# First full version of the GNN edge-attention, scatter-add and layer-norm kernel: setup phase, looped group pipeline and final normalisation, with hand-written semaphores

A Trainium2 kernel in raw Bass, reviewed for correctness before it was run.

## The reference

~~~python
import numpy as np
import jax
import jax.numpy as jnp
def _softmax(x, axis=-1):
    return jax.nn.softmax(x, axis=axis)
def _gelu(x):
    return jax.nn.gelu(x, approximate=True)
def _silu(x):
    return jax.nn.silu(x)
def _sigmoid(x):
    return jax.nn.sigmoid(x)
def _layernorm(x, axis=-1, eps=1e-05):
    m = jnp.mean(x, axis=axis, keepdims=True)
    v = jnp.var(x, axis=axis, keepdims=True)
    return (x - m) / jnp.sqrt(v + eps)
def _scatter_add(tgt, idx, src, axis=0):
    return tgt.at[idx].add(src)
def _segment_sum(src, seg, n):
    return jax.ops.segment_sum(src, seg, n)
kernel_name = 'mk_gnn_resnorm_d1_gnn_r8_5393a1'
def setup_inputs(seed: int=0):
    np.random.seed(seed)
    _w = jnp.asarray
    def _rec_inputs():
        import jax
        import jax.numpy as jnp
        _gk = jax.random.key(seed)
        x = -0.000202 + 1 * jax.random.normal(jax.random.fold_in(_gk, 1), (6250, 128), jnp.float32)
        _s = jax.random.randint(jax.random.fold_in(_gk, 2), (100000,), 0, 6250, jnp.int32)
        _d = jax.random.randint(jax.random.fold_in(_gk, 3), (100000,), 0, 6250, jnp.int32)
        _loop = jnp.arange(6250, dtype=jnp.int32)
        src = jnp.concatenate([_s, _d, _loop])
        dst = jnp.concatenate([_d, _s, _loop])
        _o = jnp.argsort(dst, stable=True)
        src = src[_o]
        dst = dst[_o]
        edge_attr_32 = 0.000196303 + 1.00016 * jax.random.normal(jax.random.fold_in(_gk, 12), (206250, 32), jnp.float32)
        edge_attr_32_n2 = 0.000196303 + 1.00016 * jax.random.normal(jax.random.fold_in(_gk, 13), (206250, 32), jnp.float32)
        edge_weight = jax.random.uniform(jax.random.fold_in(_gk, 14), (206250,), jnp.float32, 0.0, 0.999999)
        return (x, src, dst, edge_attr_32, edge_attr_32_n2, edge_weight)
    x, src, dst, edge_attr_32, edge_attr_32_n2, edge_weight = _rec_inputs()
    def _L0_gnn_setup():
        import jax, jax.numpy as jnp
        import numpy as np
        N_NODES = 6250
        N_EDGES = 100000
        D = 128
        D_RAD = 32
        D_SPH = 32
        NUM_HEADS = 8
        HEAD_DIM = D // NUM_HEADS
        AVG_NUM_NEIGHBORS = 16.0
        key = jax.random.key(seed)
        ks = jax.random.split(key, 17)
        s = lambda fan_in: 1.0 / np.sqrt(fan_in)
        return {'node_feats': jax.random.normal(ks[0], (N_NODES, D), jnp.float32), 'edge_feats': jax.random.normal(ks[1], (N_EDGES, D_RAD), jnp.float32), 'chi_scalar': jax.random.normal(ks[2], (N_EDGES, D_SPH), jnp.float32), 'cutoffs': jax.random.uniform(ks[3], (N_EDGES,), jnp.float32), 'senders': jax.random.randint(ks[4], (N_EDGES,), 0, N_NODES, jnp.int32), 'receivers': jax.random.randint(ks[5], (N_EDGES,), 0, N_NODES, jnp.int32), 'rad_W1': jax.random.normal(ks[6], (D_RAD, D), jnp.float32) * s(D_RAD), 'rad_b1': jnp.zeros((D,), jnp.float32), 'rad_W2': jax.random.normal(ks[7], (D, D), jnp.float32) * s(D), 'rad_b2': jnp.zeros((D,), jnp.float32), 'sph_W1': jax.random.normal(ks[8], (D_SPH, D), jnp.float32) * s(D_SPH), 'sph_b1': jnp.zeros((D,), jnp.float32), 'sph_W2': jax.random.normal(ks[9], (D, D), jnp.float32) * s(D), 'sph_b2': jnp.zeros((D,), jnp.float32), 'Wq': jax.random.normal(ks[10], (D, D), jnp.float32) * s(D), 'Wk': jax.random.normal(ks[11], (D, D), jnp.float32) * s(D), 'Wv': jax.random.normal(ks[12], (D, D), jnp.float32) * s(D)}
    _L0_gnn_all = _L0_gnn_setup()
    _L0_gnn_in = {k: v for k, v in _L0_gnn_all.items() if k in ('rad_W1', 'rad_b1', 'rad_W2', 'rad_b2', 'sph_W1', 'sph_b1', 'sph_W2', 'sph_b2', 'Wq', 'Wk', 'Wv')}
    del _L0_gnn_all
    return {'x': x, 'src': src, 'dst': dst, 'edge_attr_32': edge_attr_32, 'edge_attr_32_n2': edge_attr_32_n2, 'edge_weight': edge_weight, 'L0_gnn_rad_W1': _L0_gnn_in['rad_W1'], 'L0_gnn_rad_b1': _L0_gnn_in['rad_b1'], 'L0_gnn_rad_W2': _L0_gnn_in['rad_W2'], 'L0_gnn_rad_b2': _L0_gnn_in['rad_b2'], 'L0_gnn_sph_W1': _L0_gnn_in['sph_W1'], 'L0_gnn_sph_b1': _L0_gnn_in['sph_b1'], 'L0_gnn_sph_W2': _L0_gnn_in['sph_W2'], 'L0_gnn_sph_b2': _L0_gnn_in['sph_b2'], 'L0_gnn_Wq': _L0_gnn_in['Wq'], 'L0_gnn_Wk': _L0_gnn_in['Wk'], 'L0_gnn_Wv': _L0_gnn_in['Wv']}
def reference(x, src, dst, edge_attr_32, edge_attr_32_n2, edge_weight, L0_gnn_rad_W1, L0_gnn_rad_b1, L0_gnn_rad_W2, L0_gnn_rad_b2, L0_gnn_sph_W1, L0_gnn_sph_b1, L0_gnn_sph_W2, L0_gnn_sph_b2, L0_gnn_Wq, L0_gnn_Wk, L0_gnn_Wv):
    import jax
    import jax.numpy as jnp
    def _L0_gnn_ref(node_feats, edge_feats, chi_scalar, cutoffs, senders, receivers, rad_W1, rad_b1, rad_W2, rad_b2, sph_W1, sph_b1, sph_W2, sph_b2, Wq, Wk, Wv):
        import jax, jax.numpy as jnp
        import numpy as np
        N_NODES = 6250
        N_EDGES = 100000
        D = 128
        D_RAD = 32
        D_SPH = 32
        NUM_HEADS = 8
        HEAD_DIM = D // NUM_HEADS
        AVG_NUM_NEIGHBORS = 16.0
        n_nodes = node_feats.shape[0]
        w_ij = jax.nn.silu(edge_feats @ rad_W1 + rad_b1) @ rad_W2 + rad_b2
        w_ij = w_ij + (jax.nn.silu(chi_scalar @ sph_W1 + sph_b1) @ sph_W2 + sph_b2)
        w_ij = w_ij.reshape(-1, NUM_HEADS, HEAD_DIM)
        q_i = (node_feats @ Wq).reshape(-1, NUM_HEADS, HEAD_DIM)[receivers]
        k_j = (node_feats @ Wk).reshape(-1, NUM_HEADS, HEAD_DIM)[senders]
        alpha = (q_i * w_ij * k_j).sum(axis=-1) / jnp.sqrt(jnp.float32(HEAD_DIM))
        alpha = alpha * cutoffs[:, None]
        v_j = (node_feats @ Wv)[senders].reshape(-1, NUM_HEADS, HEAD_DIM)
        out = jax.ops.segment_sum(alpha[..., None] * v_j, receivers, num_segments=n_nodes) / AVG_NUM_NEIGHBORS
        return out.reshape(-1, NUM_HEADS * HEAD_DIM)
    x = _layernorm(x + _L0_gnn_ref(x, edge_attr_32, edge_attr_32_n2, edge_weight, src, dst, L0_gnn_rad_W1, L0_gnn_rad_b1, L0_gnn_rad_W2, L0_gnn_rad_b2, L0_gnn_sph_W1, L0_gnn_sph_b1, L0_gnn_sph_W2, L0_gnn_sph_b2, L0_gnn_Wq, L0_gnn_Wk, L0_gnn_Wv), axis=-1)
    return x
_drawn_inputs = setup_inputs
def setup_inputs(seed=0):
    import zlib
    import numpy as np
    out = dict(_drawn_inputs(seed))
    spreads = {'L0_gnn_rad_b1': (0.0, 0.646),
     'L0_gnn_rad_b2': (0.0, 0.392),
     'L0_gnn_sph_b1': (0.0, 0.578),
     'L0_gnn_sph_b2': (0.0, 0.361)}
    factors = {}
    for name, (base, spread) in spreads.items():
        noise = np.random.default_rng([zlib.crc32(name.encode()), seed]).standard_normal(out[name].shape)
        drawn = base * np.exp(spread * noise) if base else spread * noise
        out[name] = jnp.asarray(drawn.astype(out[name].dtype))
    for name, factor in factors.items():
        out[name] = (out[name] * factor).astype(out[name].dtype)
    return out
~~~

## The kernel

A first version; none has passed the check yet.

The kernel projects nodes into a K/V table and a three-part bf16 Q table in DRAM, then streams the dst-sorted edges in groups of 512. Each group gathers K and V by source, selects Q by a one-hot matmul over a 32-node window, runs both radial MLPs on the tensor engine, forms the per-head messages and scatters them with a second one-hot matmul into a transposed SBUF accumulator. A runtime pass count falls back to sweeping every window if a group spans more than 32 nodes. A last phase transposes the accumulator, adds the residual and applies layer norm.

~~~python
import concourse.bass as bass
from concourse import mybir
from contextlib import ExitStack
D = 128
H = 8
HD = 16
R = 32
G = 512
TG = G // 128
W = 32
NPART = 3
WP = W * NPART
def sizes(n_nodes, n_edges):
    ng = -(-n_edges // G)
    ng += ng % 2
    nc_ = -(-n_nodes // 128)
    nw = -(-n_nodes // W)
    nq = -(-(max(nw * W, n_nodes + W)) // 128) * 128
    return ng, nc_, nw, nq
def gnn_program(nc, x, xT, srcT, dstT, dstB, dst0, cutT, ef, w1, b1, w2r, w2s, b2r, b2s, wq, wk, wv, cst, out):
    f32 = mybir.dt.float32
    bf16 = mybir.dt.bfloat16
    i32 = mybir.dt.int32
    ALU = mybir.AluOpType
    ACT = mybir.ActivationFunctionType
    AX = mybir.AxisListType
    N = x.shape[0]
    NG = dst0.shape[0]
    T = NG * TG
    NC = -(-N // 128)
    NW = -(-N // W)
    NQ = -(-(max(NW * W, N + W)) // 128) * 128
    NF = N // 128
    TAIL = N - NF * 128
    KS, ES, DS, QS, HS = 6, 3, 4, 4, 2
    kvtab = nc.dram_tensor("kvtab", [NC * 128, 2 * D], f32, kind="Internal").ap()
    qtab = nc.dram_tensor("qtab", [NQ, NPART * D], bf16, kind="Internal").ap()
    ctx = ExitStack()
    with ctx:
        def sb(name, shape, dt):
            return ctx.enter_context(nc.sbuf_tensor(name, shape, dt))
        def sem(name):
            return nc.alloc_semaphore(name)
        sp, pool, act, dve, pe = nc.sync, nc.gpsimd, nc.scalar, nc.vector, nc.tensor
        bank = [ctx.enter_context(nc.psum_tensor(f"bank{i}", [128, 512], f32)) for i in range(8)]
        HB = bank[0:3]
        WB = bank[3:5]
        QB = bank[5:7]
        SB = bank[7]
        accT = sb("accT", [128, NQ], f32)
        srcS = sb("srcS", [128, T], i32)
        cutS = sb("cutS", [128, T], f32)
        rel = sb("rel", [128, T], f32)
        base = sb("base", [128, NG], f32)
        basep = sb("basep", [WP, NG], f32)
        basei = sb("basei", [1, NG], i32)
        npass = sb("npass", [1, 1], i32)
        cS = sb("cS", [128, 1 + W + 3 + 128], f32)
        pidx = cS[0:WP, 0:1]
        iota = cS[:, 1:1 + W]
        pmask = cS[0:3, 1 + W:4 + W]
        ident = cS[:, 4 + W:4 + W + 128]
        W1 = sb("W1", [128, D], f32)
        W2r = sb("W2r", [D, D], f32)
        W2s = sb("W2s", [D, D], f32)
        WA = sb("WA", [D, 3 * D], f32)
        B1 = sb("B1", [D, 2], f32)
        b2p = sb("b2p", [3, 512], bf16)
        ones3 = sb("ones3", [3, 128], bf16)
        ones = sb("ones", [128, 128], f32)
        eps = sb("eps", [128, 1], f32)
        def load_tables(dma_in):
            dma_in(srcS[:, :], srcT)
            dma_in(cutS[:, :], cutT)
            dma_in(cS[:, :], cst)
            dma_in(W2r[:, :], w2r)
            dma_in(W2s[:, :], w2s)
            dma_in(B1[:, :], b1)
            dma_in(W1[:, :], w1)
        with ExitStack() as pre:
            def psb(name, shape, dt):
                return pre.enter_context(nc.sbuf_tensor(name, shape, dt))
            xTs = psb("xTs", [128, NC * 128], f32)
            dsti = psb("dsti", [128, T], i32)
            dstf = psb("dstf", [128, T], f32)
            d0i = psb("d0i", [128, NG], i32)
            d0f = psb("d0f", [128, NG], f32)
            mm = psb("mm", [128, 8], f32)
            b2w = psb("b2w", [3, 4 * D], f32)
            b2t = psb("b2t", [3, 3 * D], bf16)
            kvs = psb("kvs", [128, 4, 2, 2 * D], f32)
            qr = psb("qr", [128, 2, 2, 4 * D], f32)
            qs = psb("qs", [128, 2, 4, NPART, D], bf16)
            zq = psb("zq", [128, NPART * D], bf16)
            s_in = sem("s_in")
            s_xt = sem("s_xt")
            s_wa = sem("s_wa")
            s_set = sem("s_set")
            s_d = sem("s_d")
            s_bad = sem("s_bad")
            s_badp = sem("s_badp")
            s_kvp = sem("s_kvp")
            s_kvc = sem("s_kvc")
            s_qp = sem("s_qp")
            s_qv = sem("s_qv")
            s_qc = sem("s_qc")
            s_kvo = [sem(f"s_kvo{i}") for i in range(4)]
            s_qo = [sem(f"s_qo{i}") for i in range(2)]
            s_zo = sem("s_zo")
            s_b2 = sem("s_b2")
            s_z = sem("s_z")
            NK = -(-NC // 2)
            NQB = -(-NC // 4)
            n_in = [0]
            def dma_in(o, i):
                sp.dma_start(o, i).then_inc(s_in, 16)
                n_in[0] += 16
            for o, i in ((WA[:, 0:D], wk), (WA[:, D:2 * D], wv), (WA[:, 2 * D:3 * D], wq)):
                sp.dma_start(o, i).then_inc(s_wa, 16)
            XC = 1024
            nx = 0
            for c in range(0, N, XC):
                e = min(N, c + XC)
                sp.dma_start(xTs[:, c:e], xT[:, c:e]).then_inc(s_xt, 16)
                nx += 16
            dma_in(dsti[:, :], dstT)
            dma_in(d0i[:, :], dst0.rearrange("(a n) -> a n", a=1).broadcast_to([128, NG]))
            dma_in(b2w[:, 0:D], b2r.rearrange("(a n) -> a n", a=1).broadcast_to([3, D]))
            dma_in(b2w[:, D:2 * D], b2s.rearrange("(a n) -> a n", a=1).broadcast_to([3, D]))
            load_tables(dma_in)
            pool.memset(xTs[:, N:NC * 128], 0.0).then_inc(s_set, 1)
            pool.memset(accT[:, :], 0.0).then_inc(s_set, 1)
            pool.memset(ones[:, :], 1.0).then_inc(s_set, 1)
            pool.memset(ones3[:, :], 1.0).then_inc(s_set, 1)
            pool.memset(eps[:, :], 1e-5).then_inc(s_set, 1)
            pool.memset(zq[:, :], 0.0).then_inc(s_z, 1)
            pe.wait_ge(s_wa, 48)
            pe.wait_ge(s_xt, nx)
            pe.wait_ge(s_set, 5)
            for c in range(NC):
                lhs = xTs[:, c * 128:(c + 1) * 128]
                b, j = c // 2, c % 2
                if j == 0 and b >= 3:
                    pe.wait_ge(s_kvc, b - 2)
                m = pe.matmul(HB[b % 3][:, j * 256:(j + 1) * 256], lhs, WA[:, 0:2 * D], start=True, stop=True)
                if j == 1 or c == NC - 1:
                    m.then_inc(s_kvp, 1)
                b, j = c // 4, c % 4
                if j == 0 and b >= 2:
                    pe.wait_ge(s_qv, b - 1)
                m = pe.matmul(QB[b % 2][:, j * 128:(j + 1) * 128], lhs, WA[:, 2 * D:3 * D], start=True, stop=True)
                if j == 3 or c == NC - 1:
                    m.then_inc(s_qp, 1)
                if c == min(7, NC - 1):
                    pe.wait_ge(s_bad, 1)
                    pe.matmul(SB[:, 0:1], ones[:, :], mm[:, 4:5], start=True, stop=True).then_inc(s_badp, 1)
            for b in range(NK):
                n = min(2, NC - 2 * b)
                act.wait_ge(s_kvp, b + 1)
                if b >= 4:
                    act.wait_ge(s_kvo[b % 4], 16 * (b // 4))
                act.activation(kvs[:, b % 4, 0:n, :], HB[b % 3][:, 0:n * 256].rearrange("p (a f) -> p a f", a=n),
                               ACT.Copy).then_inc(s_kvc, 1)
            dch = [0]
            def link(ins):
                dch[0] += 1
                ins.then_inc(s_d, 1)
                dve.wait_ge(s_d, dch[0])
            dve.wait_ge(s_in, n_in[0])
            link(dve.tensor_copy(dstf[:, :], dsti[:, :]))
            link(dve.tensor_copy(d0f[:, :], d0i[:, :]))
            def grouped(t):
                return t[:, :].rearrange("p (g t) -> p g t", t=TG)
            def spread(t):
                return t[:, :].rearrange("p (g a) -> p g a", a=1).broadcast_to([128, NG, TG])
            link(dve.tensor_tensor(grouped(rel), grouped(dstf), spread(d0f), ALU.subtract))
            link(dve.tensor_reduce(mm[:, 0:1], rel[:, :], AX.X, ALU.min))
            link(dve.tensor_reduce(mm[:, 1:2], rel[:, :], AX.X, ALU.max))
            link(dve.tensor_scalar(mm[:, 2:3], mm[:, 0:1], 0.0, None, ALU.is_lt))
            link(dve.tensor_scalar(mm[:, 3:4], mm[:, 1:2], W - 0.5, None, ALU.is_gt))
            link(dve.tensor_tensor(mm[:, 4:5], mm[:, 2:3], mm[:, 3:4], ALU.add))
            dve.nop().then_inc(s_bad, 1)
            dve.wait_ge(s_badp, 1)
            link(dve.tensor_scalar(mm[:, 5:6], SB[:, 0:1], 0.5, None, ALU.is_lt))
            link(dve.tensor_scalar(mm[:, 6:7], mm[:, 5:6], -(NW - 1.0), float(NW), ALU.mult, ALU.add))
            link(dve.tensor_copy(npass[:, :], mm[0:1, 6:7]))
            link(dve.tensor_scalar(base[:, :], d0f[:, :], mm[:, 5:6], None, ALU.mult))
            link(dve.tensor_tensor(grouped(rel), grouped(dstf), spread(base), ALU.subtract))
            link(dve.tensor_scalar(basep[:, :], base[0:WP, :], pidx, None, ALU.add))
            link(dve.tensor_copy(basei[:, :], base[0:1, :]))
            link(dve.tensor_scalar(cutS[:, :], cutS[:, :], 1.0 / 64.0, None, ALU.mult))
            bs, br_, bt = b2w[:, 2 * D:3 * D], b2w[:, 3 * D:4 * D], b2t
            link(dve.tensor_tensor(bs, b2w[:, 0:D], b2w[:, D:2 * D], ALU.add))
            link(dve.tensor_copy(bt[:, 0:D], bs))
            link(dve.tensor_tensor(br_, bs, bt[:, 0:D], ALU.subtract))
            link(dve.tensor_copy(bt[:, D:2 * D], br_))
            link(dve.tensor_tensor(bs, br_, bt[:, D:2 * D], ALU.subtract))
            link(dve.tensor_copy(bt[:, 2 * D:3 * D], bs))
            for i in range(3):
                link(dve.tensor_scalar(b2w[:, i * D:(i + 1) * D], bt[:, i * D:(i + 1) * D], pmask[:, i:i + 1], None, ALU.mult))
            link(dve.tensor_tensor(b2w[:, 0:D], b2w[:, 0:D], b2w[:, D:2 * D], ALU.add))
            link(dve.tensor_tensor(b2w[:, 0:D], b2w[:, 0:D], b2w[:, 2 * D:3 * D], ALU.add))
            for i in range(4):
                link(dve.tensor_copy(b2p[:, i * D:(i + 1) * D], b2w[:, 0:D]))
            for b in range(NQB):
                n = min(4, NC - 4 * b)
                dve.wait_ge(s_qp, b + 1)
                if b >= 2:
                    dve.wait_ge(s_qo[b % 2], 16 * (b // 2))
                v = QB[b % 2][:, 0:n * D].rearrange("p (a f) -> p a f", a=n)
                r0 = qr[:, b % 2, 0, 0:n * D].rearrange("p (a f) -> p a f", a=n)
                r1 = qr[:, b % 2, 1, 0:n * D].rearrange("p (a f) -> p a f", a=n)
                q = qs[:, b % 2, 0:n, :, :]
                link(dve.tensor_copy(q[:, :, 0, :], v))
                link(dve.tensor_tensor(r0, v, q[:, :, 0, :], ALU.subtract))
                dve.nop().then_inc(s_qv, 1)
                link(dve.tensor_copy(q[:, :, 1, :], r0))
                link(dve.tensor_tensor(r1, r0, q[:, :, 1, :], ALU.subtract))
                dve.tensor_copy(q[:, :, 2, :], r1).then_inc(s_qc, 1)
            sp.wait_ge(s_z, 1)
            for r in range(NC * 128, NQ, 128):
                sp.dma_start(qtab[r:r + 128, :], zq[:, :]).then_inc(s_zo, 16)
            nkv, nqo = [0] * 4, [0] * 2
            for b in range(NK):
                n = min(2, NC - 2 * b)
                sp.wait_ge(s_kvc, b + 1)
                sp.dma_start(kvtab[b * 256:b * 256 + n * 128, :].rearrange("(a p) f -> p a f", p=128),
                             kvs[:, b % 4, 0:n, :]).then_inc(s_kvo[b % 4], 16)
                nkv[b % 4] += 16
                if b % 2 == 1 or b == NK - 1:
                    b = b // 2
                    n = min(4, NC - 4 * b)
                    sp.wait_ge(s_qc, b + 1)
                    sp.dma_start(qtab[b * 512:b * 512 + n * 128, :].rearrange("(a p) f -> p a f", p=128),
                                 qs[:, b % 2, 0:n, :, :].rearrange("p a c f -> p a (c f)")).then_inc(s_qo[b % 2], 16)
                    nqo[b % 2] += 16
            for i in range(4):
                sp.wait_ge(s_kvo[i], nkv[i])
            for i in range(2):
                sp.wait_ge(s_qo[i], nqo[i])
            sp.wait_ge(s_zo, 16 * len(range(NC * 128, NQ, 128)))
            nc.all_engine_barrier()
        passes = nc.values_load(npass[0:1, 0:1], min_val=1, max_val=NW)
        with ExitStack() as main:
            def msb(name, shape, dt):
                return main.enter_context(nc.sbuf_tensor(name, shape, dt))
            kvt = msb("kvt", [128, KS, TG, 2 * D], f32)
            eft = msb("eft", [128, ES, G], f32)
            dbt = msb("dbt", [WP, DS, G], i32)
            qwt = msb("qwt", [WP, QS, D], bf16)
            ot = msb("ot", [WP, 2, G], bf16)
            oh = msb("oh", [128, 3, TG, W], f32)
            hs = msb("hs", [128, HS, 2, G], f32)
            t1 = msb("t1", [128, 2, TG, D], f32)
            t2 = msb("t2", [128, 2, TG, D], f32)
            al = msb("al", [128, 2, TG, H], f32)
            ac = msb("ac", [128, 2, TG, H], f32)
            msg = msb("msg", [128, 3, TG, D], f32)
            first = sem("m_first")
            m_kv = [sem(f"m_kv{i}") for i in range(KS)]
            m_ef = [sem(f"m_ef{i}") for i in range(ES)]
            m_db = [sem(f"m_db{i}") for i in range(DS)]
            m_qw = [sem(f"m_qw{i}") for i in range(QS)]
            m_l1, m_si, m_w, m_q, m_ot, m_oh = [sem(f"m_{n}") for n in ("l1", "si", "w", "q", "ot", "oh")]
            m_t1, m_t2, m_rd, m_al, m_msg, m_sc, m_acc, m_up = [
                sem(f"m_{n}") for n in ("t1", "t2", "rd", "al", "msg", "sc", "acc", "up")]
            last = sem("m_last")
            sems = range(first.num, last.num + 1)
            with nc.Fori(0, passes):
                for g in range(NG):
                    if g % 2 == 0:
                        p = g // 2
                        if p >= ES:
                            sp.wait_ge(m_l1, 4 * (p - ES + 1))
                        sp.dma_start(eft[:, p % ES, :], ef[p, :, :]).then_inc(m_ef[p % ES], 16)
                    if g >= DS:
                        sp.wait_ge(m_ot, g - DS + 1)
                    sp.dma_start(dbt[:, g % DS, :], dstB[g:g + 1, :].broadcast_to([WP, G])).then_inc(m_db[g % DS], 16)
                    if g >= QS:
                        sp.wait_ge(m_q, g - QS + 1)
                    at = sp.value_load(basei[0:1, g:g + 1], min_val=0, max_val=NQ - W)
                    sp.dma_start(qwt[:, g % QS, :],
                                 qtab[bass.ds(at, W), :].rearrange("n (c f) -> (n c) f", c=NPART)
                                 ).then_inc(m_qw[g % QS], 16)
                for g in range(NG):
                    if g >= KS:
                        pool.wait_ge(m_msg, g - KS + 1)
                    for t in range(TG):
                        pool.indirect_dma_start(
                            kvt[:, g % KS, t, :], None, kvtab,
                            bass.IndirectOffsetOnAxis(ap=srcS[:, g * TG + t:g * TG + t + 1], axis=0),
                        ).then_inc(m_kv[g % KS], 16)
                def l1(g):
                    p, o = g // 2, 64 * (g % 2)
                    pe.wait_ge(m_ef[p % ES], 16 * (p // ES + 1))
                    for j in range(2):
                        i = 2 * g + j
                        if i >= 3:
                            pe.wait_ge(m_si, i - 2)
                        q = o + 32 * j
                        pe.matmul(HB[i % 3][:, :], W1[q:q + R, :], eft[q:q + R, p % ES, :],
                                  start=True, stop=True).then_inc(m_l1, 1)
                def gq(g):
                    pe.wait_ge(m_qw[g % QS], 16 * (g // QS + 1))
                    pe.wait_ge(m_ot, g + 1)
                    if g >= 2:
                        pe.wait_ge(m_t2, g - 1)
                    for t in range(TG):
                        m = pe.matmul(QB[g % 2][:, t * D:(t + 1) * D], ot[:, g % 2, t * 128:(t + 1) * 128],
                                      qwt[:, g % QS, :], start=True, stop=True)
                    m.then_inc(m_q, 1)
                def l2(g):
                    if g >= 2:
                        pe.wait_ge(m_t1, g - 1)
                    for j, w2 in ((0, W2r), (1, W2s)):
                        pe.wait_ge(m_si, 2 * g + j + 1)
                        for t in range(TG):
                            pe.matmul(WB[g % 2][:, t * D:(t + 1) * D], hs[:, g % HS, j, t * 128:(t + 1) * 128],
                                      w2[:, :], start=(j == 0 and t == 0), stop=False, skip_group_check=True)
                    pe.matmul(WB[g % 2][:, :], ones3[:, :], b2p[:, :], start=False, stop=True,
                              skip_group_check=True).then_inc(m_w, 1)
                def scat(g):
                    pe.wait_ge(m_oh, g + 1)
                    pe.wait_ge(m_msg, g + 1)
                    if g >= 1:
                        pe.wait_ge(m_acc, g)
                    for t in range(TG):
                        m = pe.matmul(SB[:, 0:W], msg[:, g % 3, t, :], oh[:, g % 3, t, :],
                                      start=(t == 0), stop=(t == TG - 1))
                    m.then_inc(m_sc, 1)
                l1(0)
                for g in range(NG + 2):
                    if g + 1 < NG:
                        l1(g + 1)
                    if g < NG:
                        gq(g)
                        l2(g)
                    if g >= 2:
                        scat(g - 2)
                for g in range(NG):
                    if g >= HS:
                        act.wait_ge(m_w, g - HS + 1)
                    for j in range(2):
                        i = 2 * g + j
                        act.wait_ge(m_l1, i + 1)
                        act.activation(hs[:, g % HS, j, :], HB[i % 3][:, :], ACT.Silu,
                                       bias=B1[:, j:j + 1]).then_inc(m_si, 1)
                def windowT(g):
                    dve.wait_ge(m_db[g % DS], 16 * (g // DS + 1))
                    if g >= 2:
                        dve.wait_ge(m_q, g - 1)
                    dve.tensor_scalar(ot[:, g % 2, :], dbt[:, g % DS, :], basep[:, g:g + 1], None,
                                      ALU.is_equal).then_inc(m_ot, 1)
                def window(g):
                    if g >= 3:
                        dve.wait_ge(m_sc, g - 2)
                    dve.tensor_tensor(oh[:, g % 3, :, :],
                                      iota.rearrange("p (a w) -> p a w", a=1).broadcast_to([128, TG, W]),
                                      rel[:, g * TG:(g + 1) * TG].rearrange("p (t a) -> p t a", a=1)
                                      .broadcast_to([128, TG, W]), ALU.is_equal).then_inc(m_oh, 1)
                def accumulate(g):
                    at = dve.value_load(basei[0:1, g:g + 1], min_val=0, max_val=NQ - W)
                    dve.wait_ge(m_sc, g + 1)
                    if g >= 1:
                        dve.wait_ge(m_acc, g)
                    dve.tensor_tensor(accT[:, bass.ds(at, W)], accT[:, bass.ds(at, W)], SB[:, 0:W],
                                      ALU.add).then_inc(m_acc, 1)
                windowT(0)
                for g in range(NG + 2):
                    if g + 1 < NG:
                        windowT(g + 1)
                    if g < NG:
                        window(g)
                        kt = kvt[:, g % KS, :, 0:D]
                        dve.wait_ge(m_w, g + 1)
                        dve.wait_ge(m_kv[g % KS], 16 * TG * (g // KS + 1))
                        dve.tensor_tensor(t1[:, g % 2, :, :], WB[g % 2][:, :].rearrange("p (t f) -> p t f", t=TG),
                                          kt, ALU.mult).then_inc(m_t1, 1)
                        dve.wait_ge(m_q, g + 1)
                        dve.wait_ge(m_t1, g + 1)
                        dve.tensor_tensor(t2[:, g % 2, :, :], QB[g % 2][:, :].rearrange("p (t f) -> p t f", t=TG),
                                          t1[:, g % 2, :, :], ALU.mult).then_inc(m_t2, 1)
                        dve.wait_ge(m_t2, g + 1)
                        dve.tensor_reduce(al[:, g % 2, :, :].rearrange("p t h -> p (t h)"),
                                          t2[:, g % 2, :, :].rearrange("p t (h d) -> p (t h) d", h=H),
                                          AX.X, ALU.add).then_inc(m_rd, 1)
                        dve.wait_ge(m_rd, g + 1)
                        dve.tensor_tensor(ac[:, g % 2, :, :], al[:, g % 2, :, :],
                                          cutS[:, g * TG:(g + 1) * TG].rearrange("p (t a) -> p t a", a=1)
                                          .broadcast_to([128, TG, H]), ALU.mult).then_inc(m_al, 1)
                        dve.wait_ge(m_al, g + 1)
                        if g >= 3:
                            dve.wait_ge(m_sc, g - 2)
                        dve.tensor_tensor(msg[:, g % 3, :, :].rearrange("p t (h d) -> p (t h) d", h=H),
                                          kvt[:, g % KS, :, D:2 * D].rearrange("p t (h d) -> p t h d", h=H),
                                          ac[:, g % 2, :, :].rearrange("p t (h a) -> p t h a", a=1)
                                          .broadcast_to([128, TG, H, HD]), ALU.mult).then_inc(m_msg, 1)
                    if g >= 2:
                        accumulate(g - 2)
                dve.wait_ge(m_acc, NG)
                nc.all_engine_barrier()
                dve.tensor_scalar(base[:, :], base[:, :], float(W), None, ALU.add).then_inc(m_up, 1)
                dve.tensor_scalar(basep[:, :], basep[:, :], float(W), None, ALU.add).then_inc(m_up, 1)
                dve.tensor_scalar(rel[:, :], rel[:, :], -float(W), None, ALU.add).then_inc(m_up, 1)
                dve.wait_ge(m_up, 3)
                dve.tensor_copy(basei[:, :], base[0:1, :]).then_inc(m_up, 1)
                dve.wait_ge(m_up, 4)
                for i in range(KS):
                    pool.wait_ge(m_kv[i], 16 * TG * len(range(i, NG, KS)))
                pool.dma_reset(range(m_kv[0].num, m_kv[-1].num + 1))
                nc.all_engine_barrier(sems_to_clear=sems)
        with ExitStack() as fin:
            def fsb(name, shape, dt):
                return fin.enter_context(nc.sbuf_tensor(name, shape, dt))
            xs = fsb("xs", [128, NC, D], f32)
            ys = fsb("ys", [128, NC, D], f32)
            os_ = fsb("os", [128, NC, D], f32)
            st = fsb("st", [128, NC, 6], f32)
            mv = fsb("mv", [128, NC, 2], f32)
            sd = fsb("sd", [128, NC], f32)
            rs = fsb("rs", [128, NC], f32)
            f_x, f_t, f_y, f_st, f_mv, f_sd, f_rs, f_o, f_out = [
                sem(f"f_{n}") for n in ("x", "t", "y", "st", "mv", "sd", "rs", "o", "out")]
            f_z = sem("f_z")
            NB = -(-NC // 4)
            if TAIL:
                pool.memset(xs[:, NF, :], 0.0).then_inc(f_z, 1)
                sp.wait_ge(f_z, 1)
                sp.dma_start(xs[0:TAIL, NF, :], x[NF * 128:N, :]).then_inc(f_x, 16)
            sp.dma_start(xs[:, 0:NF, :], x[0:NF * 128, :].rearrange("(c p) f -> p c f", p=128)).then_inc(f_x, 16)
            for b in range(NB):
                n = min(4, NC - 4 * b)
                if b >= 8:
                    pe.wait_ge(f_y, b - 7)
                for j in range(n):
                    c = 4 * b + j
                    m = pe.transpose(bank[b % 8][:, j * D:(j + 1) * D], accT[:, c * 128:(c + 1) * 128], ident)
                m.then_inc(f_t, 1)
            dve.wait_ge(f_x, 32 if TAIL else 16)
            for b in range(NB):
                n = min(4, NC - 4 * b)
                dve.wait_ge(f_t, b + 1)
                dve.tensor_tensor(ys[:, 4 * b:4 * b + n, :], xs[:, 4 * b:4 * b + n, :],
                                  bank[b % 8][:, 0:n * D].rearrange("p (a f) -> p a f", a=n), ALU.add).then_inc(f_y, 1)
            for c in range(NC):
                dve.wait_ge(f_y, c // 4 + 1)
                dve.bn_stats(st[:, c, :], ys[:, c, :]).then_inc(f_st, 1)
            for c in range(NC):
                dve.wait_ge(f_st, c + 1)
                dve.bn_aggr(mv[:, c, :], st[:, c, :]).then_inc(f_mv, 1)
            act.wait_ge(f_mv, NC)
            act.activation(sd[:, :], mv[:, :, 1], ACT.Sqrt, bias=eps[:, :]).then_inc(f_sd, 1)
            dve.wait_ge(f_sd, 1)
            dve.reciprocal(rs[:, :], sd[:, :]).then_inc(f_rs, 1)
            dve.wait_ge(f_rs, 1)
            for c in range(NC):
                dve.tensor_scalar(os_[:, c, :], ys[:, c, :], mv[:, c, 0:1], rs[:, c:c + 1], ALU.subtract,
                                  ALU.mult).then_inc(f_o, 1)
            no = 0
            OC = 8
            for c in range(0, NF, OC):
                e = min(NF, c + OC)
                sp.wait_ge(f_o, e)
                sp.dma_start(out[c * 128:e * 128, :].rearrange("(c p) f -> p c f", p=128),
                             os_[:, c:e, :]).then_inc(f_out, 16)
                no += 16
            if TAIL:
                sp.wait_ge(f_o, NC)
                sp.dma_start(out[NF * 128:N, :], os_[0:TAIL, NF, :]).then_inc(f_out, 16)
                no += 16
            sp.wait_ge(f_out, no)
def kernel(x, src, dst, edge_attr_32, edge_attr_32_n2, edge_weight, L0_gnn_rad_W1, L0_gnn_rad_b1, L0_gnn_rad_W2,
           L0_gnn_rad_b2, L0_gnn_sph_W1, L0_gnn_sph_b1, L0_gnn_sph_W2, L0_gnn_sph_b2, L0_gnn_Wq, L0_gnn_Wk, L0_gnn_Wv):
    import numpy as np
    import concourse.bacc as bacc
    from concourse.bass_utils import run_bass_kernel_spmd
    n_nodes, n_edges = x.shape[0], src.shape[0]
    ng, _, _, _ = sizes(n_nodes, n_edges)
    pad = ng * G - n_edges
    def arr(a):
        return np.ascontiguousarray(a)
    def edge_cols(a, mode):
        a = np.pad(arr(a), (0, pad), mode=mode)
        return arr(a.reshape(ng * TG, 128).T)
    def feat(a):
        a = np.pad(arr(a), ((0, pad), (0, 0)))
        return a.reshape(ng, G, R).transpose(0, 2, 1)
    cst = np.zeros((128, 1 + W + 3 + 128), np.float32)
    cst[:, 0] = np.arange(128) // NPART
    cst[:, 1:1 + W] = np.arange(W)
    cst[0:3, 1 + W:4 + W] = np.eye(3)
    cst[:, 4 + W:] = np.eye(128)
    dst_pad = np.pad(arr(dst), (0, pad), mode="edge")
    data = {
        "x": arr(x),
        "xT": arr(arr(x).T),
        "srcT": edge_cols(src, "constant"),
        "dstT": edge_cols(dst, "edge"),
        "dstB": arr(dst_pad.reshape(ng, G)),
        "dst0": arr(dst_pad[::G]),
        "cutT": edge_cols(edge_weight, "constant"),
        "ef": arr(np.concatenate([feat(edge_attr_32), feat(edge_attr_32_n2)], 1).reshape(ng // 2, 128, G)),
        "w1": arr(np.concatenate([arr(L0_gnn_rad_W1), arr(L0_gnn_sph_W1)] * 2, 0)),
        "b1": arr(np.stack([arr(L0_gnn_rad_b1), arr(L0_gnn_sph_b1)], 1)),
        "w2r": arr(L0_gnn_rad_W2), "w2s": arr(L0_gnn_sph_W2), "b2r": arr(L0_gnn_rad_b2), "b2s": arr(L0_gnn_sph_b2),
        "wq": arr(L0_gnn_Wq), "wk": arr(L0_gnn_Wk), "wv": arr(L0_gnn_Wv), "cst": cst,
    }
    nc = bacc.Bacc("TRN2", target_bir_lowering=False, num_devices=1)
    args = {n: nc.dram_tensor(f"in_{n}", a.shape, mybir.dt.from_np(a.dtype), kind="ExternalInput").ap()
            for n, a in data.items()}
    out = nc.dram_tensor("out_0", (n_nodes, D), mybir.dt.float32, kind="ExternalOutput").ap()
    gnn_program(nc, out=out, **args)
    r = run_bass_kernel_spmd(nc, [{f"in_{n}": a for n, a in data.items()}], core_ids=[0])
    return r.results[0]["out_0"]
~~~

## The check

The check is the build for the chip, then a run in the instruction-level simulator with its race detector on. The run must end, and the outputs must be finite and agree with the reference within bounds. The ways it can end:

A. it passes
B. a data race: two accesses to the same memory (SBUF, PSUM or DRAM) that nothing orders, a PSUM bank conflict among them
C. a semaphore race: a wait that different increments can meet, or an increment or clear that is not ordered with a wait and can change what the wait sees
D. deadlock or hang: instructions wait on each other for ever, whether the build finds the cycle, the simulator stops, or the run times out
E. NaN or inf turns up in an output or on the way
F. wrong values: finite, but they differ from the reference by more than the check allows
G. a read of memory that was never written or still holds another tile's data, or an access out of bounds
H. the build refuses the kernel: no space, an operand or instruction that the hardware rules do not allow, or a check of the builder such as low-precision accumulation
I. the chip stops the program with an error

## The review, before the run

Sizes: NG=404, T=1616, NC=49, NW=196, NQ=6400, TAIL=106. Persistent tensors take about 55 KiB per partition. The scoped phases add about 66, 71 and 75 KiB, so space is safe.

**Setup.** `link` makes each DVE step it wraps wait for its own completion. K/V banks: `pe.wait_ge(s_kvc, b - 2)` covers the reader of block b-3. Q banks: `s_qv, b - 1` covers b-2, and the `nop` carrying it follows a completed wait. `kvs` and `qs` are reused only after `s_kvo` and `s_qo` reach `16 * (b // 4)` and `16 * (b // 2)`. SP issues 25 K/V stores and 13 Q stores and waits for all of them before the barrier. PE stops at c=7 for `s_bad`, which needs only loads and DVE work, so there is no cycle. Padding columns of `xTs` and rows 6272–6399 of `qtab` are zeroed.

**Windows.** A group of 512 sorted edges spans about 16–18 nodes at mean degree 33, so `npass` is 1. The all-padding last group has base 6249. 6249+32=6281 lies inside both `qtab` and `accT`, and its cutoff is 0.

**Main loop slots.**
- `kvt` (6): `m_msg, g - KS + 1` covers both K and V readers. Four gathers share a semaphore, but the wait is for all 64 and the next four are gated, so no partial count is trusted.
- `eft`: four `m_l1` increments per pair, matching `4 * (p - ES + 1)`.
- `dbt`, `qwt`, `ot`: freed by gq or windowT of g-4, g-4 and g-2.
- `HB`, `WB`, `QB`, `SB`: freed by `m_si` i-2, `m_t1` g-1, `m_t2` g-1, `m_acc` g. No engine reads a bank while PE writes it.
- `hs`: `m_w, g - HS + 1`. `oh` and `msg` (3): `m_sc, g - 2`.

**Deadlock.** scat(g-2) needs msg(g-2) and accumulate(g-3), both earlier on DVE. accumulate(g-2) follows msg(g) and needs only scat(g-2), which PE issues after l2(g). l1(g+1) needs silu 2g, which needs l2(g-2). SP never runs behind a consumer it feeds. No cycle.

**Accumulation.** In l2 only the first matmul has `start`. The Trainium skill's "PSUM — Partial Sum Buffer" says that clears the bits of the whole bank in the written quadrants, so other columns overwrite first and the second MLP and bias add. `gq` closes each matmul alone, so later clears cost nothing.

**Loop end.** Each semaphore's final count has been waited on by some engine before the clearing barrier. `dma_reset` comes after the first barrier and after Pool sees all gather counts. The clear range assumes consecutive numbers from `m_first` to `m_last`, and nothing else is allocated between.

**Final phase.** Tail rows are zeroed before the partial load. Transposes wait `f_y, b - 7`. `f_mv` reaches DVE through ACT and `f_sd`. Store waits follow `f_o` in order.

**Numerics.** 1/64 equals 1/(sqrt(16)·16). Three bf16 parts reproduce fp32 Q and bias. Feature bands 0/32/64/96 match the stacked W1. Variance is the population form.

**Doubtful places.**
1. `ac[:, g % 2]` is rewritten two groups after msg read it, with no direct DVE wait on `m_msg`. The `m_sc` wait proves only msg(g-3). However, t1(g-1) follows msg(g-2) on DVE, and DVE waits `m_t1` for it. With in-order completion this write-after-read is covered. The Trainium skill's "VectorE: DVE Perf Modes" warns about same-engine read-after-write, and each such edge in the loop has a wait.
2. The msg multiply writes a `"p t (h d) -> p (t h) d"` view, [128,32,16], from inputs shaped [128,4,8,16]. Element counts (512) and order agree and each operand has at most three free dimensions, so the result is right if the builder compares counts. A strict shape check would refuse it.
3. `W1[q:q + R, :]` reaches start partition 96 with no explicit tile position. The Trainium skill's "TensorE: Matmul & The Clock Gate" lists 96 as legal.

The msg multiply deserves the least trust. No listed rule forbids it, and the rest closes.

A 0.57, B 0.11, C 0.04, D 0.04, E 0.01, F 0.05, G 0.02, H 0.15, I 0.01

Forecast: A

## The result

The version passed the check.

## Why

The evidence is one passing run of this version. No earlier try and no run with a part left out is shown. The orderings below are read from the code, and every slip named is not run.

**Gathered K and V.** Four gathers per group share one semaphore. DVE waits `16 * TG * (g // KS + 1)`, all four gathers of that slot's turn. Pool issues no further gather into the slot until `pool.wait_ge(m_msg, g - KS + 1)`, which proves msg(g-6), the last reader. A bound one lower would prove only msg(g-7), so a gather could overwrite rows still being read.

**Q setup banks.** The increment for `s_qv` sits on a `nop`, and a `nop` is not in itself a sign that earlier engine work has finished. Here it is sound because `link(dve.tensor_tensor(r0, v, q[:, :, 0, :], ALU.subtract))` has already waited for the last read of the bank. Without that link, PE could overwrite the bank under DVE.

**The MLP bank.** Eight matmuls and a bias matmul accumulate into `WB[g % 2]`, and only one carries `start`: `start=(j == 0 and t == 0)`. It clears the written-bits of the whole bank, so the other three column blocks overwrite on their first write and add afterwards. With `start=(j == 0)`, each later block would clear the earlier ones' bits. The second MLP would then overwrite the first in three of four blocks.

**The scatter bank.** SB is single. PE waits `m_acc, g` before scat(g), and DVE waits `m_sc, g + 1` before reading. Dropping the PE wait would let a matmul write the bank while DVE reads it. The two waits also order overlapping `accT` windows: scat(g) follows accumulate(g-1), and accumulate(g) follows scat(g). DVE's own `dve.wait_ge(m_acc, g)` is therefore a second cover for that edge.

**`ac`.** Slot g % 2 is rewritten with no direct wait on msg(g-2), its earlier reader. In DVE code order msg(g-2) comes before t1(g-1), and trip g-1 waits `m_t1` for that instruction. With in-order completion the reader has ended. The run raised no race here, but it does not say which edge the detector credited.

**Window ends.** The last group is all padding, with base 6249, and its window ends before row 6281. NQ takes `max(NW * W, N + W)`, 6282 rounded up to 6400. From `NW * W` alone it would be 6272, a multiple of 128 already, and the window would leave both `qtab` and `accT`.

**Q layout.** Each row of `qtab` holds three parts; row n of the 32-row window is read as partitions 3n+c, and `cst[:, 0]` is `np.arange(128) // NPART`. Both give the same node to the same partition, and the one-hot product sums the three parts.

**Loop end.** Every final count is met by a wait before the clear: Pool for `m_kv`, PE for `m_ef` and `m_qw`, DVE for `m_acc` and `m_up`, and so on.

**The msg shapes.** The output view is [128, 32, 16] and the inputs are [128, 4, 8, 16]. The build accepted this.

Not settled: whether the loop ran more than once. At about 33 edges per node a group spans roughly 16 nodes, so one pass is expected, and the window-advance path then ran once, with no later pass to read its result. The margin to the error bound is also not shown.

## On a chip

A simulator pass leaves open the write-after-read on `ac`, which rests on DVE completing in order rather than on a direct wait. It also leaves open the multi-pass fallback, which this input probably does not exercise. This rests on the code; no chip run is shown.

## The review in hindsight

The forecast was right. What decided it was closing each reuse with a number: `m_msg, g - KS + 1` for the gathers, `m_acc, g` for the single scatter bank, and the chain from msg(g-2) through t1(g-1) for `ac`. The last has no wait of its own, and the review found the cover instead of stopping at the absence.

The place it trusted least, the msg multiply with unequal view shapes, was accepted by the build. The review leaned that way on equal counts, equal order and at most three free dimensions; the run does not show which of these the build tests.

Two steps are thinner than the rest. "SP never runs behind a consumer it feeds" is not an argument as written, since SP does wait on `m_l1`, `m_ot` and `m_q`. The sound form is that each such wait names group g-4, or pair p-6 for `eft`, and that SP has already issued every load which that earlier work needs. The review also did not single out the `s_wa`, `s_xt` and `s_in` totals (48, 112, 176), which are safe because each wait is for all the DMAs on that semaphore.

## What to carry to other kernels

For a ring of N slots, write the wait as a count and name the last reader it proves; here the ring waits reduce to "the last reader of trip g-N has finished", and a bound one lower no longer proves that by itself. When several DMAs share a semaphore, check that the wait is for all of them and that no later DMA, unless its issuer has itself waited for all of them (directly or through another engine), can add to the count before it. When several accumulation groups are open at once in the same PSUM bank and quadrants, check that `start` sits on the first matmul issued there and on no later one until all of them have closed, because it clears the written-bits of the whole bank in the quadrants it writes. When an increment sits on a `nop`, look for a completed wait on the engine work in front of it, or an explicit drain.
